# A change to a kernel

A Trainium2 kernel in Tile for eight cores. Each change is traced through the code before it is run; then its result is given, and at the end why.

## The inputs

From the reference program:

~~~python
kernel_name = 'mk_flamingo_gated_d1_seqx_r4_7d5304'
~~~

The reference program's inputs, by name, type and shape, before any split over the cores:

~~~text
x: bfloat16 [16, 128, 256]
ctx_1024: bfloat16 [16, 128, 256]
g_xattn: bfloat16 [1]
g_ffn: bfloat16 [1]
L0_xattn_Wq: bfloat16 [256, 256]
L0_xattn_Wk: bfloat16 [256, 256]
L0_xattn_Wv: bfloat16 [256, 256]
L0_xattn_Wo: bfloat16 [256, 256]
L0_xattn_bo: bfloat16 [256]
L0_ffn_controller: bfloat16 [256, 32, 4]
L0_ffn_f1: bfloat16 [256, 32, 4, 32]
L0_ffn_bias: bfloat16 [32, 4, 32]
L0_ffn_f2: bfloat16 [32, 4, 32, 256]
~~~

## The kernel

This version passes the check below.

~~~python
from contextlib import ExitStack
import ml_dtypes
import numpy as np
from concourse import bass, mybir
BF = mybir.dt.bfloat16
F32 = mybir.dt.float32
ALU = mybir.AluOpType
ACTF = mybir.ActivationFunctionType
AX = mybir.AxisListType
NEG = -1e30
def input_shard_spec():
    a = ("core_a", "core_b", "hbm")
    return {"x": (a, None, None), "ctx_1024": (a, None, None)}
def _consts():
    p = np.arange(128)
    q = np.arange(128)
    c2 = {}
    es_of = (p // 32) * 8 + (p % 32) % 8
    rep = np.zeros((128, 4, 128))
    for s in range(4):
        rep[s * 32 + es_of, s, p] = 1.0
    c2["rep"] = rep.reshape(128, 512)
    c2["gx"] = (((p % 32) // 8)[:, None] == (q // 32)[None, :]).astype(np.float32)
    t3 = np.zeros((128, 32), np.float32)
    rest = np.linspace(0.0, 1e-6, 32, dtype=np.float32)
    for k in range(3):
        part = rest.astype(ml_dtypes.bfloat16).astype(np.float32)
        t3[k] = part
        rest = rest - part
    c2["tie"] = t3
    return c2
def _pack(c):
    offs, o = {}, 0
    for k in c:
        offs[k] = (o, o + c[k].shape[1])
        o += c[k].shape[1]
    return np.concatenate(list(c.values()), axis=1).astype(np.float32).astype(ml_dtypes.bfloat16), offs, o
def kernel(tc, ins, outs):
    nc = tc.nc
    out = outs[0]
    c2 = _consts()
    a2, o2, n2 = _pack(c2)
    d2 = nc.inline_tensor(a2, name="cst2")
    with ExitStack() as es:
        sb = es.enter_context(tc.sbuf_pool(name="sb", bufs=1))
        wk = es.enter_context(tc.sbuf_pool(name="wk", bufs=2))
        ps = es.enter_context(tc.psum_pool(name="ps", bufs=2))
        es.enter_context(tc.manual_schedule())
        def pt(tag, shape, dt=F32):
            return ps.tile(shape, dt, name=f"p{tag}", tag=tag, bufs=2)
        x_sb = sb.tile([128, 2, 256], BF, name="x_sb")
        ctx_sb = sb.tile([128, 2, 256], BF, name="ctx_sb")
        wn = {k: sb.tile([128, 2, 256], BF, name=f"{k}_n") for k in ("Wq", "Wk")}
        wT = {k: sb.tile([128, 2, 256], BF, name=f"{k}_T") for k in ("Wv", "Wo")}
        cs2 = sb.tile([128, n2], BF, name="cs2")
        ctl = sb.tile([128, 2, 128], BF, name="ctl")
        bnp = sb.tile([128, 128], BF, name="bnp")
        g2 = sb.tile([128, 2], BF, name="g2")
        bop = sb.tile([128, 256], BF, name="bop")
        f1 = sb.tile([128, 2, 4096], BF, name="f1_sb")
        f2 = sb.tile([128, 32, 256], BF, name="f2_sb")
        dma = nc.sync.dma_start
        nc.gpsimd.memset(bnp[:], 0.0)
        nc.gpsimd.memset(bop[:], 0.0)
        def wload(k):
            dma(out=wn[k][:], in_=ins[f"L0_xattn_{k}"][:, :].rearrange("(a p) d -> p a d", p=128))
        nc.scalar.preload_act_table_set("natural_log_exp_and_others")
        dma(out=x_sb[:, 0, :], in_=ins["x"][0, :, :])
        wload("Wk")
        dma(out=x_sb[:, 1, :], in_=ins["x"][1, :, :])
        dma(out=ctx_sb[:], in_=ins["ctx_1024"][:, :, :].rearrange("b t d -> t b d"))
        wload("Wq")
        for k in ("Wv", "Wo"):
            nc.sync.dma_start_transpose(out=wT[k][:], in_=ins[f"L0_xattn_{k}"][:, :])
        dma(out=g2[:, 0:1], in_=ins["g_xattn"][:].unsqueeze(0).to_broadcast([128, 1]))
        dma(out=g2[:, 1:2], in_=ins["g_ffn"][:].unsqueeze(0).to_broadcast([128, 1]))
        dma(out=bnp[0:32, :], in_=ins["L0_ffn_bias"][:, :, :].rearrange("e s f -> (e s f)").rearrange("(b p) -> b p", p=128))
        dma(out=bop[0:1, :], in_=ins["L0_xattn_bo"][:].unsqueeze(0))
        dma(out=cs2[:], in_=d2[:, :])
        dma(out=ctl[:], in_=ins["L0_ffn_controller"][:, :, :].rearrange("(a p) e s -> p a (e s)", p=128))
        f1r = ins["L0_ffn_f1"][:, :, :, :].rearrange("(a p) e s f -> p a (e s f)", p=128)
        f2r = ins["L0_ffn_f2"][:, :, :, :].rearrange("e s f d -> (e s f) d").rearrange("(b p) d -> p b d", p=128)
        for h in range(2):
            dma(out=f1[:, :, 2048 * h : 2048 * h + 2048], in_=f1r[:, :, 2048 * h : 2048 * h + 2048])
        for h in range(2):
            dma(out=f2[:, 16 * h : 16 * h + 16, :], in_=f2r[:, 16 * h : 16 * h + 16, :])
        def C(k):
            a, b = o2[k]
            return cs2[:, a:b]
        warm = sb.tile([128, 512], BF, name="warm")
        nc.vector.memset(warm[:], 0.0)
        W4 = {}
        for k in ("Wk", "Wq"):
            W4[k] = sb.tile([128, 2, 16, 32], BF, name=f"{k}_4")
            nc.vector.memset(W4[k][:, :, :, 16:32], 0.0)
        ones = sb.tile([128, 128], BF, name="ones")
        nc.gpsimd.memset(ones[:], 1.0)
        ident_t = sb.tile([128, 128], BF, name="ident")
        nc.gpsimd.affine_select(
            out=ident_t[:], in_=ones[:], pattern=[[-1, 128]], compare_op=ALU.is_equal, fill=0.0, base=0, channel_multiplier=1
        )
        ident = ident_t[:]
        mqk = sb.tile([128, 128], BF, name="mqk")
        nc.gpsimd.affine_select(
            out=mqk[:], in_=warm[:, 0:128], pattern=[[-1, 128]], compare_op=ALU.is_ge, fill=NEG, base=0, channel_multiplier=1
        )
        mkq = sb.tile([128, 128], BF, name="mkq")
        nc.gpsimd.affine_select(
            out=mkq[:], in_=warm[:, 0:128], pattern=[[1, 128]], compare_op=ALU.is_ge, fill=NEG, base=0, channel_multiplier=-1
        )
        epst = sb.tile([128, 1], F32, name="epst")
        nc.gpsimd.memset(epst[:], 1e-5)
        nmx, ibd, pmX = [], [], []
        for n in ("nmx0", "nmx1"):
            t = sb.tile([128, 4, 128], BF, name=n)
            nc.gpsimd.memset(t[:], 0.0)
            nmx.append(t)
        vaug = sb.tile([128, 2, 16, 17], BF, name="vaug")
        nc.gpsimd.memset(vaug[:, :, :, 16:17], 1.0)
        for b in range(2):
            t = sb.tile([128, 4, 128], BF, name=f"pmX{b}")
            nc.gpsimd.memset(t[:], 0.0)
            pmX.append(t)
        for b in range(2):
            t = sb.tile([128, 16, 2, 32], BF, name=f"ibd{b}")
            nc.gpsimd.memset(t[:], 0.0)
            ibd.append(t)
        BMc = sb.tile([128, 32, 16], BF, name="BMc")
        ones4 = ones[:].unsqueeze(2).to_broadcast([128, 128, 16])
        nc.gpsimd.affine_select(
            out=BMc[:], in_=ones4[:, 0:32, :], pattern=[[1, 32], [0, 16]], compare_op=ALU.is_equal, fill=0.0, base=0, channel_multiplier=-1
        )
        zero4 = warm[:].rearrange("p (k g e) -> p k g e", k=32, g=4)
        nc.gpsimd.affine_select(
            out=BMc[32:36, :, :].rearrange("p k (g e) -> p k g e", g=4),
            in_=zero4[32:36],
            pattern=[[0, 32], [0, 4], [1, 4]],
            compare_op=ALU.is_equal,
            fill=NEG,
            base=0,
            channel_multiplier=-1,
        )
        nc.gpsimd.affine_select(
            out=bnp[32:36, :].rearrange("p (e f) -> p e f", e=4),
            in_=ones[32:36, :].rearrange("p (e f) -> p e f", e=4),
            pattern=[[1, 4], [0, 32]],
            compare_op=ALU.is_equal,
            fill=0.0,
            base=0,
            channel_multiplier=-1,
        )
        onesrow = sb.tile([128, 1], F32, name="onesrow")
        nc.vector.tensor_reduce(out=onesrow[:], in_=ident_t[:, 16::32], axis=AX.X, op=ALU.max)
        def ln_stats(src):
            st = wk.tile([128, 6], F32, name="st")
            nc.vector.bn_stats(out=st[:], in_=src)
            mv = wk.tile([128, 2], F32, name="mv")
            nc.vector.bn_aggr(out=mv[:], in_=st[:])
            return mv
        def ln_rstd(mv):
            ve = wk.tile([128, 1], F32, name="ve")
            nc.scalar.activation(out=ve[:], in_=mv[:, 1:2], func=ACTF.Ln, bias=epst[:])
            rs = wk.tile([128, 1], F32, name="rs")
            nc.scalar.activation(out=rs[:], in_=ve[:], func=ACTF.Exp, scale=-0.5)
            return mv, rs
        def ln_norm(src, dst, mv, rs):
            nc.vector.tensor_scalar(
                out=dst, in0=src, scalar1=mv[:, 0:1], scalar2=rs[:], op0=ALU.subtract, op1=ALU.mult
            )
        T = {}
        causal = {"S": mqk, "ST": mkq}
        def fill(tag, n, cols=512):
            w = pt(tag, [128, 512])
            for _ in range(n):
                nc.tensor.matmul(out=w[:, 0:cols], lhsT=warm[:, 0:128], rhs=warm[:, 0:cols], start=True, stop=True, skip_group_check=True)
        def masks(key, b, slots, tag):
            for i in slots:
                T[key, b, i] = pt(tag, [128, 4, 128])
                nc.tensor.matmul(
                    out=T[key, b, i][:],
                    lhsT=ident,
                    rhs=causal[key][:].unsqueeze(1).to_broadcast([128, 4, 128]),
                    start=True,
                    stop=False,
                    skip_group_check=True,
                )
        xln = sb.tile([128, 2, 256], BF, name="xln")
        kT = [sb.tile([128, 4, 128], BF, name=f"kT{b}") for b in range(2)]
        qT = [sb.tile([128, 4, 128], BF, name=f"qT{b}") for b in range(2)]
        xT = [sb.tile([128, 2, 128], BF, name=f"xT{b}") for b in range(2)]
        ctxT = [sb.tile([128, 2, 128], BF, name=f"ctxT{b}") for b in range(2)]
        copy = {"act": nc.scalar.copy, "dve": nc.vector.tensor_copy}
        def wtrans(k, tag):
            for ch in range(2):
                tp = pt(tag, [128, 256], BF)
                for et in range(2):
                    nc.tensor.transpose(
                        out=tp[:, et * 128 : et * 128 + 128], in_=wn[k][:, et, ch * 128 : ch * 128 + 128], identity=ident
                    )
                copy["dve" if ch else "act"](out=W4[k][:, ch, :, 0:16], in_=tp[:].rearrange("p (g r) -> p g r", r=16))
        def trans(dst, src, tag, eng):
            tp = pt(tag, [128, 2, 128], BF)
            for ch in range(2):
                nc.tensor.transpose(out=tp[:, ch, :], in_=src[:, ch * 128 : ch * 128 + 128], identity=ident)
            copy[eng](out=dst[:], in_=tp[:])
        def proj(k, src, vs, tag):
            p = pt(tag, [128, len(vs), 128])
            for n, v in enumerate(vs):
                for ch in range(2):
                    nc.tensor.matmul(
                        out=p[:, n, :],
                        lhsT=W4[k][:, ch, 4 * v : 4 * v + 4, :].rearrange("p g r -> p (g r)"),
                        rhs=src[:, ch, :],
                        start=ch == 0,
                        stop=ch == 1,
                        skip_group_check=True,
                    )
            return p
        def kproj(b, vs, tag, eng):
            p = proj("Wk", ctxT[b], vs, tag)
            o = kT[b][:, vs[0] : vs[-1] + 1, :]
            if eng == "act":
                nc.scalar.activation(out=o, in_=p[:], func=ACTF.Identity, bias=onesrow[:])
            else:
                nc.vector.tensor_scalar(out=o, in0=p[:], scalar1=onesrow[:], scalar2=None, op0=ALU.add)
        def qproj(b, vs, tag, eng):
            p = proj("Wq", xT[b], vs, tag)
            copy[eng](out=qT[b][:, vs[0] : vs[-1] + 1, :], in_=p[:])
        def vproj(b):
            p = pt("m", [128, 256])
            for ch in range(2):
                nc.tensor.matmul(out=p[:], lhsT=ctxT[b][:, ch, :], rhs=wT["Wv"][:, ch, :], start=ch == 0, stop=ch == 1)
            nc.scalar.copy(out=vaug[:, b, :, 0:16], in_=p[:].rearrange("p (h d) -> p h d", h=16))
        def scores(b, slots, vs=(0, 1, 2, 3)):
            for v in vs:
                for i in slots:
                    r = slice(32 * i, 32 * i + 17)
                    nc.tensor.matmul(
                        out=T["S", b, i][:, v, :], lhsT=qT[b][r, v, :], rhs=kT[b][r, v, :], start=False, stop=True, skip_group_check=True
                    )
        def rowmax(b, i):
            nc.vector.tensor_reduce(out=nmx[b][:, :, 32 * i + 16], in_=T["S", b, i][:], axis=AX.X, op=ALU.max, negate=True)
        qT2 = [sb.tile([128, 4, 128], BF, name=f"qTm{b}") for b in range(2)]
        def addmax(b, eng):
            p = pt("m", [128, 4, 128])
            nc.tensor.matmul(out=p[:], lhsT=ident, rhs=qT[b][:], start=True, stop=False, skip_group_check=True)
            for v in range(4):
                nc.tensor.matmul(out=p[:, v, :], lhsT=nmx[b][:, v, :], rhs=ident, start=False, stop=True, skip_group_check=True)
            copy[eng](out=qT2[b][:], in_=p[:])
        def scoresT(b, slots, bare=None):
            for i in slots:
                if ("ST", b, i) not in T:
                    T["ST", b, i] = pt(bare, [128, 4, 128])
                    T["bare", b, i] = True
            for v in range(4):
                for i in slots:
                    r = slice(32 * i, 32 * i + 17)
                    nc.tensor.matmul(
                        out=T["ST", b, i][:, v, :], lhsT=kT[b][r, v, :], rhs=qT2[b][r, v, :], start=("bare", b, i) in T, stop=True, skip_group_check=True
                    )
        def expo(b, i):
            pT = wk.tile([128, 4, 128], BF, name="pT", bufs=8)
            nc.scalar.activation(out=pT[:], in_=T["ST", b, i][:], func=ACTF.Exp, scale=0.25)
            if ("bare", b, i) in T:
                pm = wk.tile([128, 4, 128], BF, name="pm", bufs=4)
                nc.gpsimd.affine_select(
                    out=pm[:], in_=pT[:], pattern=[[0, 4], [1, 128]], compare_op=ALU.is_ge, fill=0.0, base=0, channel_multiplier=-1
                )
                pT = pm
            T["p", b, i] = pT
        def pv(b, slots):
            if ("po", b) not in T:
                T["po", b] = pt("m", [128, 16, 17])
            for i in slots:
                for v in range(4):
                    h = 4 * v + i
                    nc.tensor.matmul(
                        out=T["po", b][:, h, :], lhsT=T["p", b, i][:, v, :], rhs=vaug[:, b, h, :], start=True, stop=True, skip_group_check=True
                    )
        def o_norm(b):
            po = T["po", b]
            rec = wk.tile([128, 16], F32, name="rec")
            nc.vector.reciprocal(out=rec[:], in_=po[:, :, 16])
            on = wk.tile([128, 16, 16], BF, name="on")
            nc.vector.tensor_tensor(
                out=on[:], in0=po[:, :, 0:16], in1=rec[:].unsqueeze(2).to_broadcast([128, 16, 16]), op=ALU.mult
            )
            T["on", b] = on[:].rearrange("p h d -> p (h d)")
        def o_trans(b, eng):
            tp = pt("C", [128, 2, 128], BF)
            for ch in range(2):
                nc.tensor.transpose(out=tp[:, ch, :], in_=T["on", b][:, ch * 128 : ch * 128 + 128], identity=ident)
            oT = wk.tile([128, 2, 128], BF, name="oT")
            copy[eng](out=oT[:], in_=tp[:])
            T["oT", b] = oT
        def o_bias(b):
            p = pt("C", [128, 256])
            nc.tensor.matmul(out=p[:], lhsT=ones[:], rhs=bop[:], start=True, stop=False, skip_group_check=True)
            T["wo", b] = p
        def o_proj(b):
            for ch in range(2):
                nc.tensor.matmul(
                    out=T["wo", b][:], lhsT=T["oT", b][:, ch, :], rhs=wT["Wo"][:, ch, :], start=False, stop=ch == 1, skip_group_check=True
                )
        def f_x1(b):
            x1 = wk.tile([128, 256], F32, name="x1")
            nc.vector.scalar_tensor_tensor(
                out=x1[:], in0=T["wo", b][:], scalar=tg[:, 0:1], in1=x_sb[:, b, :], op0=ALU.mult, op1=ALU.add
            )
            T["x1", b] = x1
        ob = sb.tile([128, 2, 256], BF, name="ob")
        def f_stats(b):
            T["mv", b] = ln_stats(T["x1", b][:])
        def f_rstd(b):
            T["mv", b] = ln_rstd(T["mv", b])
        def f_norm(b):
            xl = wk.tile([128, 256], BF, name="xl")
            ln_norm(T["x1", b][:], xl[:], *T["mv", b])
            T["xl", b] = xl
        def f_xlT(b):
            tp = pt("A", [128, 2, 128], BF)
            for ch in range(2):
                nc.tensor.transpose(out=tp[:, ch, :], in_=T["xl", b][:, ch * 128 : ch * 128 + 128], identity=ident)
            xlT = wk.tile([128, 2, 128], BF, name="xlT")
            nc.scalar.copy(out=xlT[:], in_=tp[:])
            T["xlT", b] = xlT
        def f_tie(b):
            pl = pt("m", [128, 4, 32])
            nc.tensor.matmul(
                out=pl[:], lhsT=ones[:], rhs=C("tie").unsqueeze(1).to_broadcast([128, 4, 32]), start=True, stop=False, skip_group_check=True
            )
            T["pl", b] = pl
        def f_logits(b):
            for ch in range(2):
                nc.tensor.matmul(
                    out=T["pl", b][:], lhsT=ctl[:, ch, :], rhs=T["xlT", b][:, ch, :], start=False, stop=ch == 1, skip_group_check=True
                )
        def f_route(b):
            pl = T["pl", b]
            mx = wk.tile([128, 4], F32, name="mx")
            nc.vector.tensor_reduce(out=mx[:], in_=pl[:], axis=AX.X, op=ALU.max)
            pm = pmX[b][:].rearrange("p g t -> p (g t)")
            diag = bass.AP(tensor=pm.tensor, offset=pm.offset, ap=[list(pm.ap[0]), [160, 4], [1, 32]])
            nc.vector.tensor_tensor(out=diag, in0=pl[:], in1=mx[:].unsqueeze(2).to_broadcast([128, 4, 32]), op=ALU.is_equal)
            T["diag", b] = diag
        def f_perm(b):
            pbd = wk.tile([128, 4, 128], BF, name="pbd")
            tps = [pt(tag, [128, 2, 128], BF) for tag in "AB"]
            for g in range(4):
                nc.tensor.transpose(out=tps[g // 2][:, g % 2, :], in_=pmX[b][:, g, :], identity=ident)
            nc.vector.tensor_copy(out=pbd[:, 0:2, :], in_=tps[0][:])
            nc.scalar.copy(out=pbd[:, 2:4, :], in_=tps[1][:])
            T["pbd", b] = pbd
        def f_dispatch(b, hfs=(0, 1)):
            if hfs[0] == 0:
                T["dT", b] = wk.tile([128, 2, 2, 4, 64], BF, name="dT")
            dT = T["dT", b]
            for hf in hfs:
                for ch in range(2):
                    pd = pt("AB"[ch], [128, 4, 64])
                    nc.tensor.matmul(
                        out=pd[:],
                        lhsT=T["xl", b][:, ch * 128 : ch * 128 + 128],
                        rhs=T["pbd", b][:, :, hf * 64 : hf * 64 + 64],
                        start=True,
                        stop=True,
                        skip_group_check=True,
                    )
                    copy["act" if ch == 0 else "dve"](out=dT[:, hf, ch, :, :], in_=pd[:])
        def f_rep(b):
            px = pt("m", [128, 4, 128])
            rep = C("rep").rearrange("p (s r) -> p s r", s=4)
            for s in range(4):
                nc.tensor.matmul(out=px[:, s, :], lhsT=rep[:, s, :], rhs=T["diag", b], start=True, stop=True, skip_group_check=True)
            T["px", b] = px
        def f_pX(b):
            pc = wk.tile([128, 4, 128], BF, name="pc")
            nc.scalar.copy(out=pc[:], in_=T["px", b][:])
            pX = wk.tile([128, 4, 128], BF, name="pX")
            nc.gpsimd.tensor_tensor(out=pX[:], in0=pc[:], in1=C("gx").unsqueeze(1).to_broadcast([128, 4, 128]), op=ALU.mult)
            T["pX", b] = pX
        def f_bias(b):
            T["pi", b] = [pt("C", [128, 16, 16]) for _ in range(2)]
            for hf in range(2):
                nc.tensor.matmul(
                    out=T["pi", b][hf][:], lhsT=bnp[:], rhs=BMc[:, 16 * hf : 16 * hf + 16, :], start=True, stop=False, skip_group_check=True
                )
        def f_inner(b, hf):
            dT = T["dT", b]
            pi = T["pi", b][hf]
            for kk in range(16):
                k = 16 * hf + kk
                for ch in range(2):
                    nc.tensor.matmul(
                        out=pi[:, kk, :].rearrange("p (g e) -> p g e", g=4),
                        lhsT=f1[:, ch, k * 128 : k * 128 + 128],
                        rhs=dT[:, hf, ch, :, kk * 4 : kk * 4 + 4],
                        start=False,
                        stop=ch == 1,
                        skip_group_check=True,
                    )
            t = ibd[b][:, 8 * hf : 8 * hf + 8, :, :]
            piv = pi[:].rearrange("p (a two) (g e) -> p a two g e", two=2, g=4)
            for par in range(2):
                o = t[:, :, par, :].rearrange("p a (g e) -> p a g e", g=4)[:, :, :, 4 * par : 4 * par + 4]
                if hf == 0:
                    nc.scalar.activation(out=o, in_=piv[:, :, par, :, :], func=ACTF.Relu)
                else:
                    nc.vector.tensor_scalar(out=o, in0=piv[:, :, par, :, :], scalar1=0.0, scalar2=None, op0=ALU.max)
        def f_second(b, sets):
            t = ibd[b]
            if ("it", b) not in T:
                T["it", b] = wk.tile([128, 4, 256], BF, name="it")
            it = T["it", b]
            for s in sets:
                p2 = pt("AB"[s % 2], [128, 256])
                for par in range(2):
                    for j in range(4):
                        a = s * 4 + j
                        nc.tensor.matmul(
                            out=p2[32 * j : 32 * j + 32, :],
                            lhsT=t[:, a, par, :],
                            rhs=f2[:, 2 * a + par, :],
                            start=par == 0,
                            stop=par == 1,
                            skip_group_check=True,
                            tile_position=(0, 32 * j),
                        )
                copy["act" if s % 2 == 0 else "dve"](out=it[:, s, :], in_=p2[:])
        def f_out(b):
            pf = pt("m", [128, 256])
            for s in range(4):
                nc.tensor.matmul(out=pf[:], lhsT=T["pX", b][:, s, :], rhs=T["it", b][:, s, :], start=s == 0, stop=s == 3)
            nc.vector.scalar_tensor_tensor(
                out=ob[:, b, :], in0=pf[:], scalar=tg[:, 1:2], in1=T["x1", b][:], op0=ALU.mult, op1=ALU.add
            )
        every = [sb.tile([128, 8, 256], BF, name=f"every{b}") for b in range(2)]
        outv = out[:, :, :].rearrange("(r b) t d -> b t r d", b=2)
        al, lo, hi = (0, 1, 2, 3), (0, 1), (2, 3)
        fill("m", 1)
        masks("S", 0, lo, "A")
        masks("S", 0, hi, "B")
        mv0 = ln_rstd(ln_stats(x_sb[:, 0, :]))
        mv1 = ln_stats(x_sb[:, 1, :])
        ln_norm(x_sb[:, 0, :], xln[:, 0, :], *mv0)
        wtrans("Wk", "C")
        mv1 = ln_rstd(mv1)
        trans(ctxT[0], ctx_sb[:, 0, :], "m", "dve")
        trans(xT[0], xln[:, 0, :], "m", "dve")
        wtrans("Wq", "C")
        ln_norm(x_sb[:, 1, :], xln[:, 1, :], *mv1)
        kproj(0, lo, "m", "act")
        kproj(0, hi, "m", "dve")
        qproj(0, lo, "C", "act")
        qproj(0, hi, "C", "dve")
        trans(ctxT[1], ctx_sb[:, 1, :], "m", "act")
        trans(xT[1], xln[:, 1, :], "m", "act")
        scores(0, al, lo)
        scores(0, al, hi)
        for i in range(4):
            rowmax(0, i)
        kproj(1, al, "m", "act")
        qproj(1, al, "m", "act")
        masks("S", 1, lo, "C")
        masks("S", 1, hi, "A")
        tg = sb.tile([128, 2], F32, name="tg")
        eg = sb.tile([128, 2], F32, name="eg")
        nc.scalar.activation(out=eg[:], in_=g2[:], func=ACTF.Exp, scale=2.0)
        rg = sb.tile([128, 2], F32, name="rg")
        e1 = sb.tile([128, 2], F32, name="e1")
        nc.gpsimd.tensor_scalar(out=e1[:], in0=eg[:], scalar1=1.0, scalar2=None, op0=ALU.add)
        vproj(0)
        scores(1, al)
        addmax(0, "act")
        vproj(1)
        for i in range(4):
            rowmax(1, i)
        scoresT(0, lo, "B")
        masks("ST", 0, hi, "C")
        scoresT(0, hi)
        nc.vector.reciprocal(out=rg[:], in_=e1[:])
        nc.gpsimd.tensor_scalar(out=tg[:], in0=rg[:], scalar1=-2.0, scalar2=1.0, op0=ALU.mult, op1=ALU.add)
        for i in range(4):
            expo(0, i)
        addmax(1, "dve")
        masks("ST", 1, hi, "A")
        fill("B", 3, 256)
        pv(0, hi)
        pv(0, lo)
        o_norm(0)
        scoresT(1, lo, "B")
        scoresT(1, hi)
        for i in range(4):
            expo(1, i)
        o_bias(0)
        fill("C", 2, 256)
        o_trans(0, "dve")
        fill("C", 2, 256)
        o_proj(0)
        f_x1(0)
        cc = es.enter_context(tc.collective(replica_groups=[list(range(8))], shared_outs=[e[:] for e in every], sems=2))
        fill("C", 3, 256)
        pv(1, hi)
        pv(1, lo)
        f_tie(0)
        f_stats(0)
        f_rstd(0)
        fill("B", 5, 256)
        o_bias(1)
        o_norm(1)
        f_norm(0)
        o_trans(1, "act")
        f_xlT(0)
        fill("B", 2, 256)
        o_proj(1)
        f_logits(0)
        f_x1(1)
        f_route(0)
        f_stats(1)
        f_tie(1)
        fill("B", 6, 256)
        f_perm(0)
        f_rstd(1)
        f_rep(0)
        f_bias(0)
        f_dispatch(0, (0,))
        f_norm(1)
        f_dispatch(0, (1,))
        f_xlT(1)
        f_inner(0, 0)
        f_logits(1)
        f_route(1)
        f_pX(0)
        f_inner(0, 1)
        f_perm(1)
        f_second(0, lo)
        f_dispatch(1)
        f_second(0, hi)
        f_bias(1)
        f_inner(1, 0)
        f_rep(1)
        f_pX(1)
        f_out(0)
        cc.remote_dma_broadcast_einops(every[0][:], ob[:, 0, :], remote_sem=cc.sems[0], repeat="R p f -> S p R f")
        f_inner(1, 1)
        f_second(1, al)
        f_out(1)
        cc.remote_dma_broadcast_einops(every[1][:], ob[:, 1, :], remote_sem=cc.sems[1], repeat="R p f -> S p R f")
        for b in range(2):
            cc.wait_inc(cc.sems[b], 16, acquire=[every[b][:]])
            nc.sync.dma_start(out=outv[b], in_=every[b][:])
~~~

## The check

Each version is built for the chip and then run in the instruction-level simulator with its race detector on. The run must end, and the outputs must be finite and agree with the reference within bounds. A version can fail by a data race, a semaphore race, a deadlock, NaN or inf, wrong values, a read of memory that it has not written, or a refusal by the build. The simulator fills memory that was never written with NaN and refuses most reads of bytes that still belong to an earlier tile. Tile gives a tile its slot at its first write; tiles of one tag take their slots in the order in which the code first writes them, while other ready work may be reordered; a deadlock over slots is found when the kernel is built.

## Change 1, to the kernel above

~~~diff
--- before.py
+++ after.py
@@ -2,6 +2,7 @@
 import ml_dtypes
 import numpy as np
 from concourse import bass, mybir
+from concourse.libnrt import get_dma_mask_from_physical, logical_to_physical_core_id
 BF = mybir.dt.bfloat16
 F32 = mybir.dt.float32
 ALU = mybir.AluOpType
@@ -541,11 +542,29 @@
         f_rep(1)
         f_pX(1)
         f_out(0)
-        cc.remote_dma_broadcast_einops(every[0][:], ob[:, 0, :], remote_sem=cc.sems[0], repeat="R p f -> S p R f")
         f_inner(1, 1)
         f_second(1, al)
         f_out(1)
-        cc.remote_dma_broadcast_einops(every[1][:], ob[:, 1, :], remote_sem=cc.sems[1], repeat="R p f -> S p R f")
+        for arm in tc.SwitchCoreId([mybir.EngineType.Pool], n=512):
+            rank = arm.logical % 8
+            parity = arm.node_id_4 & 1
+            first = arm.logical - rank
+            phys = [logical_to_physical_core_id(first + r, parity, trn_type="TRN2") for r in range(8)]
+            assert phys[rank] == int(arm) % 128 and {p // 8 for p in phys} == {phys[0] // 8}
+            for b in range(2):
+                cc.remote_dma(
+                    every[b][:, rank, :],
+                    ob[:, b, :],
+                    remote_sem=cc.sems[b],
+                    pid=phys[0] % 8,
+                    routing_id=arm.pa.rid,
+                    dma_engine_mask=get_dma_mask_from_physical(phys[rank], phys[0]),
+                )
+                if rank == 0:
+                    cc.wait_inc(
+                        cc.sems[b],
+                        sum(bin(get_dma_mask_from_physical(p, phys[0])).count("1") for p in phys),
+                        acquire=[every[b][:]],
+                    )
         for b in range(2):
-            cc.wait_inc(cc.sems[b], 16, acquire=[every[b][:]])
             nc.sync.dma_start(out=outv[b], in_=every[b][:])
~~~

### Trace

1. The diff, hunk by hunk.
   - Import hunk: adds `get_dma_mask_from_physical` and `logical_to_physical_core_id`. It touches no buffer.
   - Tail, removal: the broadcast of `ob[:, 0, :]` into `every[0]` after `f_out(0)`, and that of `ob[:, 1, :]` into `every[1]` after `f_out(1)`.
   - Tail, addition: a switch over core ids on Pool with `n=512`. Each arm issues two `cc.remote_dma` calls, from `ob[:, b, :]` ([128, 256]) to `every[b][:, rank, :]` ([128, 256]), on `cc.sems[b]`.
   - Tail, wait: `cc.wait_inc(cc.sems[b], 16, acquire=[every[b][:]])` goes from the final loop. A wait with a summed count stands under `if rank == 0`.
   - The final store `nc.sync.dma_start(out=outv[b], in_=every[b][:])` is unchanged and stays outside the switch.
   - No PSUM tag, SBUF tile or pool changes.

2. Compute order around the removed broadcast. `f_out(0)` writes `ob[:, 0, :]` and `f_out(1)` writes `ob[:, 1, :]`, both on Vector. Could moving the first send later lose data? Nothing after `f_out(0)` writes `ob[:, 0, :]`; the only other writer has `b=1` in the middle index. The source is intact when the arm runs. PSUM rotations of "A", "B" and "m" are untouched, because the removed call used no PSUM. This closes on the `ob[:, b, :]` index in `f_out`.

3. Core numbers. `rank = arm.logical % 8` and `first = arm.logical - rank`. For logical 0, rank is 0 and first is 0. For logical 5, rank is 5 and first is 0. For logical 511, rank is 7 and first is 504. `phys` lists eight physical ids of the group, and the assert requires `phys[rank] == int(arm) % 128` and one chip (`p // 8` equal). A false assert would stop the build, but the helper bodies are not printed, so neither result can be derived. The arithmetic itself is consistent: eight ranks and one chip of eight cores, which agrees with the Trainium skill's count of eight NeuronCores per chip.

4. Destination. The argument is `pid=phys[0] % 8`, and it does not depend on `rank`. Rank 0 sends to `phys[0]`, rank 3 sends to `phys[0]`, and rank 7 sends to `phys[0]`. The slice depends on the sender, `every[b][:, rank, :]`. On the core of rank 0, slices 0 to 7 of `every[0]` and of `every[1]` are therefore all written, each by one sender. No two senders share a slice, so overlapping writes do not arise there.

5. Increments and wait on rank 0. Each sender uses the mask `get_dma_mask_from_physical(phys[rank], phys[0])`. The wait counts the set bits of that same function over every `p` in `phys`. Does the changed count disagree with the old constant 16? The old wait covered eight broadcasts, so 16 meant two increments per sender. The new total is formed from the masks actually passed, and its value need not be 16. If each engine in a mask posts one increment, as the Trainium skill's DMA page describes for a transfer's participating engines, sum and increments agree. Whether `remote_dma` posts exactly one per mask bit is in unseen code. `cc.sems[0]` and `cc.sems[1]` are separate, so the `b=0` wait cannot be met by `b=1` traffic. No contradiction is visible.

6. Does rank 0 block its peers? Its Pool order is: send b=0, wait sems[0], send b=1, wait sems[1]. Peers run send b=0, then send b=1, with no wait in their arms. Rank 0's wait on sems[0] needs its own first send, issued before it, and seven peer sends, none of which needs rank 0's second send. The printed lines show no cycle. Any ready handshake belongs to `tc.collective`, whose body is not printed.

7. Operand legality. `ob` and `every` are BF16 SBUF tiles. The destination slice has partition stride in dim 0 and 256 contiguous elements, 512 bytes per partition. Rank 7 covers elements 1792 to 2047 of 2048, in bounds. No PSUM operand is involved. The new calls use the queue of Pool, whose earlier work (`f_pX` multiply, `affine_select` for the masks) is complete in program terms and shares no bytes with `every`.

8. The remaining reader: `nc.sync.dma_start(out=outv[b], in_=every[b][:])`. Who writes those bytes on each core?
   - Core of rank 0: the eight senders of step 4, acquired by the wait.
   - Core of rank 1: a writer of its own `every[0]` is needed. Rank 0 sends to `phys[0]`, rank 1 sends to `phys[0]`, and so on to rank 7. None sends to `phys[1]`.
   - Core of rank 4: the same search gives none.
   - Core of rank 7: none again.

   Is there any other writer? `every` is allocated with `sb.tile([128, 8, 256], BF, name=f"every{b}")`. No `memset`, copy or DMA load names it; its other appearances are `shared_outs`, the sends, the `acquire` and the final store. In the passing code the `"R p f -> S p R f"` broadcast filled all eight slices on every core. That writer is gone for seven cores.

9. Could the store be restricted to rank 0? The final `for b in range(2)` stands at the indentation of the switch statement, after it, and not in any arm. It is issued on the Sync queue of every core. Cores 1 to 7 have no `wait_inc` on this path, and none could help, because no increment or data is addressed to them. The store on those cores reads 128 partitions by 2048 elements of a tile that nothing wrote, for `b=0` first and then for `b=1`.

10. Could a local image be taken as written? The `out` argument names `every[b][:, rank, :]` of the local handle, so Tile may record a local write and let the build pass. The bytes travel to the `pid` core, however, and even a local landing would fill only one slice of eight. At rank 3, slices 0 to 2 and 4 to 7 would still be unwritten. The suspicion holds either way.

11. Effect. `outv` covers all eight ranks' rows of `out`, so each core from 1 to 7 copies memory filled with NaN over its whole output. The one escape is a check that looks only at the first core's output and does not object to the reads elsewhere. Nothing printed states such a selection: `input_shard_spec` covers inputs only, and the passing code took care to fill every core.

12. Weighing. Steps 2, 4, 6 and 7 close. Step 5 leaves only the unseen increment rule. Steps 8 and 9 give a fault that is certain on every schedule for seven of eight cores: the closing store reads `every[b]`, which no sender reaches. It is met first as a read of never-written memory, with NaN in `out` as its consequence. The forecast is a failure by an unwritten read, with some doubt over whether cores other than the first are inspected.

Verdict before the run: it reads memory that it has not written, or goes out of bounds (chance of passing: 36 in 100).

### Result

The version read memory that it had not written, or went out of bounds.

~~~text
concourse.bass_interp.WorkerFailure: Worker process crashed during simulation: 3 (exit code 1), 6 (exit code 1), 8 (exit code 1)
Worker 3 raised RuntimeError: Attempt to read data for sbuf tensor every0_192 (id: 48) accessed memory that's uninitialized
(The other workers' errors are in this exception's `raised`, and on stderr.)
~~~

## Why change 1 failed

Another version passed the same check. Against the failing version:

~~~diff
--- before.py
+++ after.py
@@ -150,6 +150,9 @@
             base=0,
             channel_multiplier=-1,
         )
+        every = [sb.tile([128, 8, 256], BF, name=f"every{b}") for b in range(2)]
+        for e in every:
+            nc.gpsimd.memset(e[:].rearrange("p r f -> p (r f)").bitcast(F32), 0.0)
         onesrow = sb.tile([128, 1], F32, name="onesrow")
         nc.vector.tensor_reduce(out=onesrow[:], in_=ident_t[:, 16::32], axis=AX.X, op=ALU.max)
         def ln_stats(src):
@@ -435,7 +438,6 @@
             nc.vector.scalar_tensor_tensor(
                 out=ob[:, b, :], in0=pf[:], scalar=tg[:, 1:2], in1=T["x1", b][:], op0=ALU.mult, op1=ALU.add
             )
-        every = [sb.tile([128, 8, 256], BF, name=f"every{b}") for b in range(2)]
         outv = out[:, :, :].rearrange("(r b) t d -> b t r d", b=2)
         al, lo, hi = (0, 1, 2, 3), (0, 1), (2, 3)
         fill("m", 1)
~~~

The seven cores other than rank 0 store a tile that nobody has filled. In every arm the send is `cc.remote_dma(every[b][:, rank, :], ob[:, b, :], ..., pid=phys[0] % 8, ...)`: `rank` picks the slice, but the target is always `phys[0]`. So eight slices land on rank 0 and none on the others.

The final `nc.sync.dma_start(out=outv[b], in_=every[b][:])` stands outside the switch and runs everywhere. By the settled rule, a store after the join waits for the largest count over the arms, and the join pads the others up to it. The other cores are thus let through to a tile without a writer. The message names it on worker 3: `every0_192`, "accessed memory that's uninitialized". Workers 6 and 8 crashed too, but their errors are not printed. In the original kernel `repeat="R p f -> S p R f"` filled all eight slices on every core.

Hunk 1's `nc.gpsimd.memset(...)` on both `every` tiles gives the bytes a writer; hunk 2 only drops the later allocation. This silences the check: seven cores then store zeros. That it passes makes it likely that only rank 0's output is compared. The rule, a refusal to read unwritten memory, comes from the stated check and the message. By the code, a chip (not run) would store stale SBUF bytes on seven cores, while rank 0's result would be unaffected by that read.

On a chip. Only the checker objects to this; by the code and the pages no harm to the result on a chip follows (not run).

The trace in hindsight. The forecast was right, decided by steps 4, 8 and 9. Step 6 is false in "Its Pool order is: send b=0, wait sems[0], send b=1, wait sems[1]": `cc.wait_inc` has no `block_collective=True`, so it executes nothing on Pool and holds neither send; the later accesses of `every[b]` wait. Its conclusion of no cycle survives. Step 11's "copies memory filled with NaN over its whole output" and step 12's "NaN in `out` as its consequence" did not occur: the read itself raised.

Step 5's doubt about increments per mask bit rested on unseen code, as did step 3's assert; the passing version, which keeps both, settles them for the simulator. Step 11's escape was half true: zeros on seven cores pass, yet the read is still refused.

To carry over. When a broadcast to all cores becomes sends to one core, list for each other core who still writes the buffer that its unchanged store reads after the switch.
